# A change to a kernel

A Trainium2 kernel in Tile. Each change is traced through the code before it is run; then its result is given, and at the end why.

## The inputs

From the reference program:

~~~python
kernel_name = 'mk_flamingo_gated_d4_seqx_r8_1a2d3a'
~~~

The reference program's inputs, by name, type and shape:

~~~text
x: float32 [128, 64, 128]
ctx_768: float32 [128, 64, 96]
mask_BxS2_bk0: bool [128, 64]
mask_BxS2_bf1: bool [128, 64]
g_xattn: float32 [4]
g_ffn: float32 [4]
L0_xattn_W_q: float32 [128, 512]
L0_xattn_W_k: float32 [96, 512]
L0_xattn_W_v: float32 [96, 512]
L0_xattn_W_o: float32 [512, 128]
L0_xattn_b_o: float32 [128]
L0_ffn_sim_matrix: float32 [128, 16]
L0_ffn_gates: float32 [16]
L0_ffn_q_proj: float32 [16, 128, 64]
L0_ffn_k_proj: float32 [16, 128, 64]
L0_ffn_v_proj: float32 [16, 128, 64]
L0_ffn_o_proj: float32 [16, 64, 128]
L1_xattn_Wq: float32 [128, 512]
L1_xattn_Wk: float32 [96, 512]
L1_xattn_Wv: float32 [96, 512]
L1_xattn_Wo: float32 [512, 128]
L1_xattn_bo: float32 [128]
L1_ffn_w_freq_real: float32 [128, 128]
L1_ffn_w_freq_imag: float32 [128, 128]
L1_ffn_bias: float32 [128]
L2_xattn_Wq: float32 [128, 128]
L2_xattn_bq: float32 [128]
L2_xattn_Wk: float32 [96, 128]
L2_xattn_bk: float32 [128]
L2_xattn_Wv: float32 [96, 128]
L2_xattn_bv: float32 [128]
L2_xattn_Wo: float32 [128, 128]
L2_xattn_bo: float32 [128]
L2_ffn_gate_w: float32 [32, 128]
L2_ffn_gate_bias: float32 [32]
L2_ffn_expert_gate: float32 [32, 64, 128]
L2_ffn_expert_up: float32 [32, 64, 128]
L2_ffn_expert_down: float32 [32, 128, 64]
L2_ffn_shared_gate: float32 [128, 128]
L2_ffn_shared_up: float32 [128, 128]
L2_ffn_shared_down: float32 [128, 128]
L3_xattn_g_norm: float32 [128]
L3_xattn_null_kv: float32 [2, 64]
L3_xattn_Wq: float32 [128, 1024]
L3_xattn_Wkv: float32 [96, 2048]
L3_xattn_Wout: float32 [1024, 128]
L3_xattn_g_out: float32 [128]
L3_ffn_U1: float32 [128, 32]
L3_ffn_V1: float32 [32, 512]
L3_ffn_b1: float32 [512]
L3_ffn_U2: float32 [512, 32]
L3_ffn_V2: float32 [32, 128]
L3_ffn_b2: float32 [128]
~~~

## The kernel

This version passes the check below. Parts that the changes do not touch are left out, as marked.

~~~python
from contextlib import ExitStack
import numpy as np
import concourse.bass as bass
import concourse.tile as tile
from concourse import bass_utils, mybir
from concourse._compat import with_exitstack
F32 = mybir.dt.float32
U8 = mybir.dt.uint8
U32 = mybir.dt.uint32
AF = mybir.ActivationFunctionType
ALU = mybir.AluOpType
AX = mybir.AxisListType
P = 128
NB, SQ, DM = 128, 64, 128
DC = 96
NTOK = NB * SQ
NT = NTOK // P
NP = NT // 2
NG = NT // 4
FMAX = float(np.finfo(np.float32).max)
EPS = 1e-5
class Cols:
    def __init__(self, **widths):
        self.at, n = {}, 0
        for k, w in widths.items():
            self.at[k] = (n, n + w)
            n += w
        self.n = n
# ... lines 29 to 38 stand in the diff
    "cst": Cols(ident=128, ones=128, iota=16, tri=16, causal=128),
    "row": Cols(gx=4, gf=4, b0=128, b1=128, b1f=128, b2=128, b3f=128, gates=16, gb=32, nk=64, go=128),
}
@with_exitstack
def flamingo_kernel(ctx: ExitStack, tc: tile.TileContext, a: dict, out: bass.AP):
    nc = tc.nc
    vec, act, pool, pe = nc.vector, nc.scalar, nc.gpsimd, nc.tensor
    const = ctx.enter_context(tc.tile_pool(name="const", bufs=1))
    wpool = ctx.enter_context(tc.tile_pool(name="weights", bufs=1))
    psum = ctx.enter_context(tc.tile_pool(name="psum", bufs=1, space=bass.MemoryType.PSUM))
    def bank(name):
        return psum.tile([P, 512], F32, tag="one", name=name, bufs=4)
    def banks(name):
        return psum.tile([P, 2, 512], F32, tag="two", name=name, bufs=2)
    def views(t, key):
        return {k: t[:, lo:hi] for k, (lo, hi) in LAY[key].at.items()}
    def weights(key, queue=nc.sync):
        tag = "wx" if key.endswith("x") else "wf"
        t = wpool.tile([P, LAY[key].n], F32, tag=tag, name=f"w_{key}")
        queue.dma_start(out=t, in_=a[key])
        return views(t, key)
    def load(t, key, lo, hi, rows=slice(None)):
        nc.sync.dma_start(out=t, in_=a[key][rows, lo:hi])
    cst_t = const.tile([P, LAY["cst"].n], F32, name="cst_t")
    cst = views(cst_t, "cst")
    ident = cst["ident"]
# ... lines 65 to 67 left out
    ctxT = const.tile([DC + 1, NTOK], F32, name="ctxT")
    x_out = out.rearrange("b s c -> (b s) c").rearrange("(t p) c -> p t c", p=P)
    W = {}
# ... lines 71 to 91 left out
        for lo, hi in ((512, 1024), (1024, 2048)):
# ... lines 93 to 95 left out
        for lo, hi in ((2048, 4096), (4096, 8192)):
# ... lines 97 to 99 left out
    tg = const.tile([P, 8], F32, name="tg")
    act.activation(tg, row_t[:, 0:8], AF.Tanh)
    gbias = {}
    def gated_bias(key):
        if key not in gbias:
            n = dict(b0=0, b1=1, b1f=5, b2=2, b3f=7, go=3)[key]
            gbias[key] = const.tile([P, DM], F32, name=f"gbias_{key}")
            dve.tensor_scalar(gbias[key], row[key], tg[:, n:n + 1], None, ALU.mult)
        return gbias[key]
    nhalf = const.tile([P, 4], F32, name="nhalf")
    pool.memset(nhalf, -0.5)
    def bc(ap, axis, n):
        shape = list(ap.shape)
        shape.insert(axis, n)
        return ap.unsqueeze(axis).to_broadcast(shape)
# ... lines 115 to 128 left out
    dve, actor, gps, mat, sp = engines = [InOrder(e) for e in (vec, act, pool, pe, nc.sync)]
    def opened(name, bufs=1, side=None):
        pl = tc.tile_pool(name=name, bufs=bufs, side=side, reuse_waits="tile")
        return pl
    RIGHT = "right"
# ... lines 134 to 136 left out
        def step(self):
            if self.front:
                self.front = next(self.gen)
# ... lines 140 to 143 left out
        def __init__(self, engines, wk, late, w, off, p, name, qs, ks, mask=None, null=None, vrows=DC):
# ... lines 145 to 148 left out
        def new(self, tag, shape, bufs=1):
            return self.home.get(tag, self.wk).tile(shape, F32, tag=tag, name=f"{tag}_{self.name}", bufs=bufs)
# ... lines 151 to 205 left out
        def power(self):
            s16 = self.s.rearrange("p a r k -> p (a r) k")
            self.act.activation(s16, s16, AF.Exp)
        def divide(self):
            s16 = self.s.rearrange("p a r k -> p (a r) k")
            den, rec = self.new("den", [P, 16]), self.new("rec", [P, 16])
            self.dve.tensor_reduce(den, s16, AX.X, ALU.add)
            self.dve.reciprocal(rec, den)
            self.at = self.s if self.null is None else self.new("at", [P, 8, 2, 64])
            self.pool.tensor_tensor(self.at.rearrange("p a r k -> p (a r) k"), s16[:, :, 0:64], bc(rec, 2, 64), ALU.mult)
        def turn(self):
            self.aT = self.new("aT", [P, 2, 4, P])
            for t in range(2):
                ps = bank(f"psa_{self.name}_{t}")
                for j in range(4):
                    self.pe.transpose(ps[:, j * P:(j + 1) * P], self.at[:, t * 4 + j].rearrange("p r k -> p (r k)"), ident)
                self.act.copy(self.aT[:, t].rearrange("p j q -> p (j q)"), ps)
# ... lines 223 to 247 left out
        def new(self, tag, shape, bufs=1):
            return self.wk.tile(shape, F32, tag=tag, name=f"{tag}_{self.name}", bufs=bufs)
# ... lines 250 to 292 left out
    def cross(key, gate, bias, masked, nxt, ahead, start, mixed=False):
        yield False
        w = W[key]
        with opened(f"{key}_3") as late, opened(f"{key}_2") as wk, opened(f"{key}_1") as one:
# ... lines 297 to 302 left out
            N = [Norm(engines, wk, f"{key}_{p}") for p in range(NP)]
            xp = [x[:, 2 * p:2 * p + 2, :] for p in range(NP)]
            def norm(p, N=N, bias=bias, tag="ln_xn"):
                N[p].scaled(xp[p], tag)
                gps.tensor_tensor(xp[p], xp[p], bc(gated_bias(bias), 1, 2), ALU.add)
            def add(p):
                ps = bank(f"pso_{key}_{p}")
                H[p].project(ps)
                add_pair(p, ps, gate)
# ... lines 312 to 356 left out
    def l0_ffn(ahead):
        w = W["l0f"]
        XS = 5
        with opened("l0f_0", side=RIGHT) as fr:
# ... lines 361 to 366 left out
            dve.tensor_tensor(sq, w["sim"], w["sim"], ALU.mult)
# ... lines 368 to 377 left out
            dve.tensor_tensor(simn[:, 0:16], w["sim"], sr, ALU.mult)
            yield True
            st = [{} for _ in range(NG)]
            def small(g, tag, shape, dt=F32, bufs=1):
                st[g][tag] = wk.tile(shape, dt, tag=tag, name=f"{tag}_l0f_{g}", bufs=bufs)
                return st[g][tag]
# ... lines 384 to 386 left out
            def big(g, tag, bufs=1):
                st[g][tag] = homes[tag in FRONT].tile([P, 512], F32, tag=HOME.get(tag, tag), name=f"{tag}_l0f_{g}", bufs=bufs)
                return st[g][tag]
# ... lines 390 to 406 left out
            def norm(g):
                t0 = 4 * g
                xn = big(g, "xn").rearrange("p (t c) -> p t c", c=P)
                for t in range(4):
                    actor.activation(xn[:, t, :], x[:, t0 + t, :], AF.Identity, bias=st[g]["nb"][:, t:t + 1],
                                   scale=st[g]["rr"][:, t:t + 1])
            def transposes(g):
                xn = st[g]["xn"].rearrange("p (t c) -> p t c", c=P)
                ps = bank(f"psx_l0f_{g}")
                for t in range(4):
                    mat.transpose(ps[:, t * P:(t + 1) * P], xn[:, t, :], ident)
                actor.copy(big(g, "xT", 3), ps)
# ... lines 419 to 457 left out
            def spread(g):
# ... lines 459 to 465 left out
            def fetch(g):
                wv = st[g]["wd"].rearrange("(j r) q -> r j q", r=2)
# ... lines 468 to 484 left out
            with opened("l0f_2") as wk2, opened("l0f_wb") as wbp:
# ... lines 486 to 488 left out
                def weigh(g, c, flip):
                    xs = wk2.tile([P, 2, 512], F32, tag="xs", name=f"xs_l0f_{g}_{c}_{flip}", bufs=XS)
                    dve.tensor_tensor(xs, st[g][f"wb{c}{flip}"], bc(st[g]["xT"], 1, 2), ALU.mult)
                    st[g][f"xs{c}{flip}"] = xs
                def qkv(g, c):
# ... lines 494 to 496 left out
                    xs = [[st[g][f"xs{c}{flip}"][:, i, :] for flip in range(2)] for i in range(2)]
# ... lines 498 to 502 left out
                    for i in range(2):
                        j = 2 * c + i
                        for flip in range(2):
                            mat.matmul(acc[flip * 64:(flip + 1) * 64, 1, :], lhsT=w[("va", "vb")[flip]][:, j * 64:(j + 1) * 64],
                                       rhs=xs[i][flip], start=j == 0, stop=j == 7)
                def leave(g):
                    acc = st[g]["qkv"]
                    actor.activation(big(g, "qT")[0:64, :], acc[0:64, 0, :], AF.Copy, scale=0.125)
                    actor.copy(big(g, "kT")[0:64, :], acc[64:128, 0, :])
                    actor.copy(big(g, "vT"), acc[:, 1, :])
                def scores(g):
                    S = st[g]
                    ps = S["pss"] = bank(f"pss_l0f_{g}")
                    for t in range(4):
                        cols = slice(t * P, (t + 1) * P)
# ... lines 518 to 526 stand in the diff
                    m, den = small(g, "m", [P, 4]), small(g, "den", [P, 4])
                    dve.tensor_reduce(m, s, AX.X, ALU.max)
                    dve.tensor_scalar(m, m, -1.0, None, ALU.mult)
                    at = big(g, "at")
                    for t in range(4):
                        actor.activation(at[:, t * P:(t + 1) * P], s[:, t, :], AF.Exp, bias=m[:, t:t + 1], accum_out=den[:, t:t + 1])
                def divide(g):
                    S = st[g]
                    rec = small(g, "rec", [P, 4])
                    dve.reciprocal(rec, S["den"])
                    for t in range(4):
                        cols = slice(t * P, (t + 1) * P)
                        actor.activation(S["at"][:, cols], S["at"][:, cols], AF.Copy, scale=rec[:, t:t + 1])
                def turn(g):
                    S = st[g]
                    ps = bank(f"psa_l0f_{g}")
                    for t in range(4):
                        mat.transpose(ps[:, t * P:(t + 1) * P], S["at"][:, t * P:(t + 1) * P], ident)
                    actor.copy(big(g, "aT"), ps)
                def heads(g):
                    S = st[g]
# ... lines 548 to 554 stand in the diff
                    dve.tensor_tensor(mix, st[g][f"wb{c}0"], bc(st[g]["oT"], 1, 2), ALU.mult)
                    st[g][f"mix{c}"] = mix
                def experts(g, c):
                    if c == 0:
                        st[g]["yo"] = bank(f"psy_l0f_{g}")
                    for i in range(2):
                        j = 2 * c + i
                        mat.matmul(st[g]["yo"], lhsT=w["o"][:, j * P:(j + 1) * P], rhs=st[g][f"mix{c}"][:, i, :],
                                  start=j == 0, stop=j == 7)
                def rows(g):
                    actor.copy(big(g, "ys"), st[g]["yo"])
# ... lines 566 to 570 left out
                def add(g):
                    xs = x[:, 4 * g:4 * g + 4, :].rearrange("p t c -> p (t c)")
                    dve.scalar_tensor_tensor(xs, st[g]["psback"], tg[:, 4:5], xs, ALU.mult, ALU.add)
                    st[g].clear()
                PLAN = [
# ... lines 576 to 585 left out
                weigh(0, 0, 1)
                for i in range(NG + 2):
                    for n, (lag, f, *more) in enumerate(PLAN):
                        if 0 <= i + lag < NG:
                            f(i + lag, *more)
                        if i == n == 0:
                            router(1)
                            spread(1)
                            fetch(1)
                    if i == 1:
# ... lines 596 to 795 stand in the diff
        BIG = 3.0e38
        ahead().step()
        with opened("l2f_0", 2, RIGHT) as fr:
            homes = {True: fr}
            MAIN = ("ys",)
            st = [{} for _ in range(NG)]
            def new(g, tag, shape, dt=F32, bufs=2):
                st[g][tag] = homes[tag not in MAIN].tile(shape, dt, tag=tag, name=f"{tag}_l2f_{g}", bufs=bufs)
                return st[g][tag]
            def statistics(g):
                sts, mv = new(g, "sts", [P, 4, 6]), new(g, "mv", [P, 4, 2])
# ... lines 807 to 810 left out
                rs, rr = new(g, "rs", [P, 4]), new(g, "rr", [P, 4])
                gps.tensor_scalar(rs, mv[:, :, 1], EPS, None, ALU.add)
                gps.tensor_tensor(rr, rs, nhalf, ALU.pow)
            def norm(g):
                xn = new(g, "xn", [P, 4, P], bufs=1)
                for t in range(4):
                    dve.tensor_scalar(xn[:, t, :], x[:, 4 * g + t, :], st[g]["mv"][:, t, 0:1], st[g]["rr"][:, t:t + 1],
                                      ALU.subtract, ALU.mult)
            def transposes(g):
                ps = bank(f"psx_l2f_{g}")
                for t in range(4):
                    mat.transpose(ps[:, t * P:(t + 1) * P], st[g]["xn"][:, t, :], ident)
                actor.copy(new(g, "xT", [P, 512]), ps)
            def logits(g):
                ps = st[g]["psl"] = bank(f"psl_l2f_{g}")
                for t in range(4):
                    mat.matmul(ps[32 * t:32 * t + 32, 0:P], lhsT=w["gw"], rhs=st[g]["xT"][:, t * P:(t + 1) * P],
                               start=True, stop=True)
                actor.copy(new(g, "lgT", [P, P], bufs=1), ps[:, 0:P])
            def sigmoid(g):
                mat.transpose(st[g]["psl"][:, P:2 * P], st[g]["lgT"], ident)
                actor.activation(new(g, "sc", [P, 4, 32]).rearrange("p t e -> p (t e)"), st[g]["psl"][:, P:2 * P], AF.Sigmoid)
                gps.memset(new(g, "mk", [P, 4, 32]), 0.0)
            def groups(g):
                ch, m8, gs = new(g, "ch", [P, 4, 32]), new(g, "m8", [P, 16, 8]), new(g, "gs", [P, 4, 4])
                dve.tensor_tensor(ch, st[g]["sc"], bc(row["gb"], 1, 4), ALU.add)
                c8 = ch.rearrange("p t (g e) -> p (t g) e", e=8)
                for i in range(16):
                    dve.max(m8[:, i, :], c8[:, i, :])
# ... lines 840 to 846 stand in the diff
                dve.tensor_tensor(eq.rearrange("p t a b -> p t (a b)"), eq.rearrange("p t a b -> p t (a b)"),
                                  bc(cst["tri"], 1, 4), ALU.mult)
                dve.tensor_tensor(gt.rearrange("p t a b -> p (t a b)"), gt.rearrange("p t a b -> p (t a b)"),
                                  eq.rearrange("p t a b -> p (t a b)"), ALU.add)
                dve.tensor_reduce(rank, gt.rearrange("p t a b -> p (t a) b"), AX.X, ALU.add)
                dve.tensor_scalar(gm, rank, 2.0, None, ALU.is_lt)
            def best_experts(g):
                mk, b8, rp = st[g]["mk"], new(g, "b8", [P, 4, 8]), new(g, "rp", [P, 4, 32])
                dve.copy_predicated(mk.rearrange("p t (g e) -> p (t g) e", e=8), bc(st[g]["gm"], 2, 8),
                                    st[g]["ch"].rearrange("p t (g e) -> p (t g) e", e=8))
# ... lines 857 to 860 left out
            def shares(g):
                rp, wt, dn, rc = st[g]["rp"], new(g, "wt", [P, 4, 32]), new(g, "dn", [P, 4]), new(g, "rc", [P, 4])
                dve.tensor_scalar(rp, rp, -BIG, None, ALU.is_equal)
                dve.tensor_tensor(wt, rp, st[g]["sc"], ALU.mult)
                dve.tensor_reduce(dn, wt, AX.X, ALU.add)
                dve.tensor_scalar(dn, dn, 1e-20, None, ALU.add)
                dve.reciprocal(rc, dn)
                dve.tensor_tensor(wt, wt, bc(rc, 2, 32), ALU.mult)
                dve.tensor_scalar(wt, wt, 2.5, None, ALU.mult)
# ... lines 870 to 876 stand in the diff
                    sp.dma_start(out=wd_[:, t * P:(t + 1) * P], in_=wT[32 * t:32 * t + 32, :])
            def fetch(g):
                wv = st[g]["wd"].rearrange("(j r) q -> r j q", r=2)
                for c in range(4):
                    wb = wbp.tile([P, 4, 512], F32, tag="wb", name=f"wb_l2f_{g}_{c}")
                    for r in range(2):
                        sp.dma_start(out=wb[r * 64:(r + 1) * 64], in_=wv[r, 4 * c:4 * c + 4].partition_broadcast(64))
                    st[g]["wb", c] = wb
            def hidden(g, j):
                xT = st[g]["xT"]
                wg, wu = (w[k][:, j * P:(j + 1) * P] for k in "gu") if j < 16 else (w["sg"], w["su"])
                gu = st[g]["gu", j] = banks(f"psgu_l2f_{g}_{j}")
# ... lines 889 to 906 left out
            def leave(g):
                actor.copy(new(g, "ys", [P, 512]), st[g]["yo"])
            def rows(g):
# ... lines 910 to 912 left out
            def add(g):
                xs = x[:, 4 * g:4 * g + 4, :].rearrange("p t c -> p (t c)")
                dve.scalar_tensor_tensor(xs, st[g]["psback"], tg[:, 6:7], xs, ALU.mult, ALU.add)
                st[g].clear()
            PLAN = {
# ... lines 918 to 945 left out
    def l3_cross(ahead):
        w = W["l3x"]
        rs = (64 ** -0.5) ** 0.5
        one = ctx.enter_context(opened("l3x_0", side=RIGHT))
# ... lines 950 to 962 left out
        ps = bank("psnv")
# ... lines 964 to 970 left out
        N = [Norm(engines, one, f"l3x_{p}") for p in range(NP)]
# ... lines 972 to 1028 left out
    def l3_ffn(ahead):
        w = {}
        with opened("l3f_0", 2, RIGHT) as wk, ExitStack() as stack:
# ... lines 1032 to 1041 left out
                rs, rr = (wk.tile([P, 4], F32, tag=k, name=f"{k}_{nm}") for k in ("rs", "rr"))
# ... lines 1043 to 1048 left out
                xn = st[i]["xn", c] = wk.tile([P, 4, P], F32, tag="xn", name=f"xn_l3f_{g}")
# ... lines 1050 to 1054 left out
            def transposes(i, c):
                ps = bank(f"psx_l3f_{4 * i + c}")
                for t in range(4):
                    mat.transpose(ps[:, t * P:(t + 1) * P], st[i]["xn", c][:, t, :], ident)
                xT = st[i]["xT", c] = wk.tile([P, 512], F32, tag="xT", name=f"xT_l3f_{4 * i + c}", bufs=4)
                actor.copy(xT, ps)
# ... lines 1061 to 1084 left out
            def leave(i):
                st[i]["qT"] = wk2.tile([P, 512], F32, tag="qT", name=f"qT_l3f_{i}")
                actor.copy(st[i]["qT"], st[i]["psq"])
            def out_(i):
                for k in range(2):
                    pss = {c: bank(f"psy_l3f_{i}_{c}") for c in (2 * k, 2 * k + 1)}
                    for t in range(4):
                        cols = slice(t * P, (t + 1) * P)
                        for c in pss:
                            rows = slice(32 * c, 32 * c + 32)
                            mat.matmul(pss[c][:, cols], lhsT=st[i]["qT"][rows, cols], rhs=w["v2"][rows, :],
                                       start=True, stop=True)
                    for c in pss:
                        t0 = 16 * i + 4 * c
                        xs = x[:, t0:t0 + 4, :].rearrange("p t c -> p (t c)")
                        dve.scalar_tensor_tensor(xs, pss[c], tg[:, 7:8], xs, ALU.mult, ALU.add)
                        nc.sync.dma_start(out=x_out[:, t0:t0 + 4, :], in_=x[:, t0:t0 + 4, :])
            for n in range(-7, NG + 2):
                if n == -1:
                    w.update(W["l3f"])
                    wk2 = stack.enter_context(opened("l3f_2", 2))
# ... lines 1106 to 1123 left out
    def ahead(n):
        return lambda: layers[n + 1]
# ... lines 1126 to 1140 left out
    for k, (lo, hi) in LAY[key].at.items():
        m = _rows(np.asarray(parts[k], np.float32).reshape(-1, hi - lo))
        got.append(m)
    return np.ascontiguousarray(np.concatenate(got, axis=1))
# ... lines 1145 to 1148 left out
def _layout(i):
# ... lines 1150 to 1152 left out
    for name, key in (("m0", "mask_BxS2_bk0"), ("m1", "mask_BxS2_bf1")):
        f[name] = i[key].reshape(NT, 2, SQ).transpose(1, 0, 2).reshape(2, NT * SQ)
    f["l0x"] = _pack("l0x", q=i["L0_xattn_W_q"], k=i["L0_xattn_W_k"], v=_v_cols(i["L0_xattn_W_v"]),
                     o=_o_rows(i["L0_xattn_W_o"]))
    f["l1x"] = _pack("l1x", q=i["L1_xattn_Wq"], k=i["L1_xattn_Wk"], v=_v_cols(i["L1_xattn_Wv"]),
                     o=_o_rows(i["L1_xattn_Wo"]))
    def halves(m, flip):
        m = m.reshape(8, 2, P, -1)
        a = np.concatenate([m[:, flip, :64], m[:, 1 - flip, 64:]], axis=1)
        return a.transpose(1, 0, 2).reshape(P, -1)
    qk = np.concatenate([i["L0_ffn_q_proj"], i["L0_ffn_k_proj"]], axis=2)
# ... lines 1164 to 1178 stand in the diff
                     sg=i["L2_ffn_shared_gate"].T, su=i["L2_ffn_shared_up"].T, sd=i["L2_ffn_shared_down"].T)
    wkv, wo = i["L3_xattn_Wkv"], i["L3_xattn_Wout"]
    nk, nv = i["L3_xattn_null_kv"]
    f["l3x"] = _pack("l3x", q=i["L3_xattn_Wq"], k=wkv[:, :1024],
                     v=np.concatenate([np.concatenate([_v_cols(wkv[:, c:c + 512]) for c in (1024, 1536)], axis=1),
                                       np.tile(nv, 16)[None]]),
                     o=np.concatenate([_o_rows(wo[c:c + 512]) for c in (0, 512)], axis=1),
                     gn=i["L3_xattn_g_norm"][:, None], nv=np.concatenate([nv, nv])[:, None])
    f["l3f"] = _pack("l3f", u1=i["L3_ffn_U1"], v1=np.tile(i["L3_ffn_V1"], (4, 1)),
                     u2=i["L3_ffn_U2"].reshape(4, P, 32).transpose(1, 0, 2).reshape(P, -1),
                     v2=np.tile(i["L3_ffn_V2"], (4, 1)), b1=i["L3_ffn_b1"].reshape(4, P).T)
    f["cst"] = _pack("cst", ident=np.eye(P), ones=np.ones((P, P)), iota=np.tile(np.arange(16), (P, 1)),
                     tri=np.tile(np.tril(np.ones((4, 4)), -1).reshape(1, 16), (P, 1)),
                     causal=np.kron(np.eye(2), np.tril(np.ones((SQ, SQ)))))
    vecs = dict(gx=i["g_xattn"], gf=i["g_ffn"], b0=i["L0_xattn_b_o"], b1=i["L1_xattn_bo"], b1f=i["L1_ffn_bias"],
                b2=i["L2_xattn_bo"], b3f=i["L3_ffn_b2"], gates=i["L0_ffn_gates"], gb=i["L2_ffn_gate_bias"],
# ... lines 1195 to 1209 left out
~~~

## The check

Each version is built for the chip and then run in the instruction-level simulator with its race detector on. The run must end, and the outputs must be finite and agree with the reference within bounds. A version can fail by a data race, a semaphore race, a deadlock, NaN or inf, wrong values, a read of memory that it has not written, or a refusal by the build. The simulator fills memory that was never written with NaN and refuses most reads of bytes that still belong to an earlier tile. Tile gives a tile its slot at its first write; tiles of one tag take their slots in the order in which the code first writes them, while other ready work may be reordered; a deadlock over slots is found when the kernel is built.

## Change 1, to the kernel above

~~~diff
--- before.py
+++ after.py
@@ -29,10 +29,10 @@
 XA = dict(q=512, k=512, v=512, o=512)
 LAY = {
     "l0x": Cols(**XA),
-    "l0f": Cols(qa=8 * 128, qb=8 * 128, va=8 * 64, vb=8 * 64, o=8 * 128, sim=16, st=128),
+    "l0f": Cols(qa=8 * 128, qb=8 * 128, va=8 * 64, vb=8 * 64, o=8 * 128, sim=16, st=64),
     "l1x": Cols(**XA),
     "l1f": Cols(re=128, im=128, dc=128, ds=128, dn=128),
-    "l2x": Cols(q=128, k=128, v=128, o=128, bq=1, bd=4),
+    "l2x": Cols(q=128, k=128, v=128, o=128, bq=1, bd=4, hot=62, ex=128, own=4),
     "l2f": Cols(gw=32, g=2048, u=2048, d=2048, sg=128, su=128, sd=128),
     "l3x": Cols(q=1024, k=1024, v=1024, o=1024, gn=1, nv=1),
     "l3f": Cols(u1=32, v1=512, u2=128, v2=128, b1=4),
@@ -518,9 +518,9 @@
                         mat.matmul(ps[:, cols], lhsT=S["qT"][0:64, cols], rhs=S["kT"][0:64, cols], start=True, stop=True)
                     ps = bank(f"psvd_l0f_{g}")
                     for t in range(4):
-                        cols = slice(t * P, (t + 1) * P)
-                        mat.matmul(ps[:, cols], lhsT=S["vT"][:, cols], rhs=w["st"], start=True, stop=True)
-                    actor.copy(big(g, "vd"), ps)
+                        mat.matmul(ps[:, t * 64:(t + 1) * 64], lhsT=S["vT"][:, t * P:(t + 1) * P], rhs=w["st"],
+                                   start=True, stop=True)
+                    actor.copy(big(g, "vd")[:, 0:256], ps[:, 0:256])
                 def softmax(g):
                     S = st[g]
                     dve.copy_predicated(s, bc(causal, 1, 4), S["pss"].rearrange("p (t k) -> p t k", k=P))
@@ -548,7 +548,9 @@
                     ps = bank(f"pso_l0f_{g}")
                     for t in range(4):
                         cols = slice(t * P, (t + 1) * P)
-                        mat.matmul(ps[:, cols], lhsT=S["vd"][:, cols], rhs=S["aT"][:, cols], start=True, stop=True)
+                        for half in range(2):
+                            mat.matmul(ps[half * 64:(half + 1) * 64, cols], lhsT=S["vd"][:, t * 64:(t + 1) * 64],
+                                       rhs=S["aT"][:, cols], start=True, stop=True)
                     actor.copy(big(g, "oT"), ps)
                 def mixed(g, c):
                     mix = wk2.tile([P, 2, 512], F32, tag="xs", name=f"mix_l0f_{g}_{c}", bufs=XS)
@@ -596,200 +598,216 @@
                         W["l1x"] = weights("l1x", sp)
     def l2_cross(ahead):
         stack = ExitStack()
-        with opened("l2x_0", 2, RIGHT) as wk:
-            w_t = wk.tile([P, LAY["l2x"].n], F32, name="w_l2x", bufs=1)
-            load(w_t, "l2x", 0, LAY["l2x"].n)
-            w = views(w_t, "l2x")
-            bqs = wk.tile([P, 1], F32, name="bqs", bufs=1)
-            dve.tensor_scalar(bqs, w["bq"], 8 ** -0.5, None, ALU.mult)
-            v = wk.tile([P, 4, 4, 2, 32], F32, name="vz", bufs=1)
-            gps.memset(v, 0.0)
-            hot = wk.tile([P, 2, 32], F32, name="hot_v", bufs=1)
-            gps.memset(hot, 0.0)
+        keep = ctx.enter_context(opened("l2x_v", 1, RIGHT))
+        early, late = ExitStack(), ExitStack()
+        wk = early.enter_context(opened("l2x_0", 2, RIGHT))
+        w_t = keep.tile([P, LAY["l2x"].n], F32, name="w_l2x")
+        load(w_t, "l2x", 0, LAY["l2x"].n)
+        w = views(w_t, "l2x")
+        bqs = wk.tile([P, 1], F32, name="bqs", bufs=1)
+        dve.tensor_scalar(bqs, w["bq"], 8 ** -0.5, None, ALU.mult)
+        v = keep.tile([P, 4, 4, 2, 32], F32, name="vz")
+        gps.memset(v, 0.0)
+        hot = [w["hot"][:, 30 - 2 * a:62 - 2 * a] for a in range(8)]
+        wv = w["v"].rearrange("p (c r d) -> p r c d", r=2, d=8)
+        yield True
+        cm = wk.tile([DC + 1, NB], F32, name="cm", bufs=1)
+        for c in range(4):
+            b0 = slice(c * NB // 4, (c + 1) * NB // 4)
+            dve.tensor_reduce(cm[:, b0], ctxT[:, c * NTOK // 4:(c + 1) * NTOK // 4].rearrange("p (b k) -> p b k", k=SQ),
+                              AX.X, ALU.add)
+            yield True
+        dve.tensor_scalar(cm, cm, 1.0 / SQ, None, ALU.mult)
+        ps = bank("psvm")
+        mat.matmul(ps[:, 0:NB], lhsT=w["v"][0:DC + 1, :], rhs=cm, start=True, stop=True)
+        vmT = keep.tile([P, NB], F32, name="vmT")
+        actor.copy(vmT, ps[:, 0:NB])
+        yield True
+        sg, su = [{} for _ in range(NG)], [{} for _ in range(NP)]
+        def small(g, tag, shape):
+            sg[g][tag] = wk.tile(shape, F32, tag=tag, name=f"{tag}_l2x_{g}")
+            return sg[g][tag]
+        def statistics(g):
+            sts, mv = small(g, "sts", [P, 4, 6]), small(g, "mv", [P, 4, 2])
+            for t in range(4):
+                dve.bn_stats(sts[:, t, :], x[:, 4 * g + t, :])
+            for t in range(4):
+                dve.bn_aggr(mv[:, t, :], sts[:, t, :])
+            rs, rr, nb = small(g, "rs", [P, 4]), small(g, "rr", [P, 4]), small(g, "nb", [P, 4])
+            gps.tensor_scalar(rs, mv[:, :, 1], EPS, None, ALU.add)
+            gps.tensor_tensor(rr, rs, nhalf, ALU.pow)
+            gps.tensor_tensor(nb, mv[:, :, 0], rr, ALU.mult)
+            gps.tensor_scalar(nb, nb, -1.0, None, ALU.mult)
+        def norm(g):
+            xn = sg[g]["xn"] = wk.tile([P, 4, P], F32, tag="xn", name=f"xn_l2x_{g}", bufs=1)
+            for t in range(4):
+                actor.activation(xn[:, t, :], x[:, 4 * g + t, :], AF.Identity, bias=sg[g]["nb"][:, t:t + 1],
+                                 scale=sg[g]["rr"][:, t:t + 1])
+            xs = x[:, 4 * g:4 * g + 4, :]
+            gps.tensor_tensor(xs, xs, bc(gated_bias("b2"), 1, 4), ALU.add)
+        def transposes(g):
+            ps = bank(f"psx_l2x_{g}")
+            for t in range(4):
+                mat.transpose(ps[:, t * P:(t + 1) * P], sg[g]["xn"][:, t, :], ident)
+            xT = sg[g]["xT"] = wk.tile([P, 512], F32, tag="xT", name=f"xT_l2x_{g}", bufs=1)
+            actor.copy(xT, ps)
+        def qk(g):
+            ps = bank(f"psq_l2x_{g}")
+            mat.matmul(ps, lhsT=w["q"], rhs=sg[g]["xT"], start=True, stop=True)
+            qT = sg[g]["q"] = wk.tile([P, 512], F32, tag="qT", name=f"qT_l2x_{g}")
+            actor.activation(qT, ps, AF.Identity, bias=bqs, scale=8 ** -0.5)
+            ps = bank(f"psk_l2x_{g}")
+            mat.matmul(ps, lhsT=w["k"][0:DC + 1, :], rhs=ctxT[:, g * 512:(g + 1) * 512], start=True, stop=True)
+            kT = sg[g]["k"] = wk.tile([P, 512], F32, tag="kT", name=f"kT_l2x_{g}")
+            actor.copy(kT, ps)
+        def spread(u):
+            for t in range(2):
+                q0 = (u % 2) * 256 + t * P
+                kb = su[u]["kb", t] = wk.tile([P, 2, 4, SQ], F32, tag="kb", name=f"kb_l2x_{u}_{t}")
+                gps.tensor_tensor(kb, bc(sg[u // 2]["k"][:, q0:q0 + P].rearrange("p (b k) -> p b k", k=SQ), 2, 4),
+                                  bc(bc(w["bd"], 1, 2), 3, SQ), ALU.mult)
+        def scores(u):
+            su[u]["sc"] = sc = [banks(f"sc_l2x_{u}_{i}") for i in range(2)]
+            for t in range(2):
+                q0 = (u % 2) * 256 + t * P
+                for b in range(2):
+                    for c in range(4):
+                        rows = slice(32 * c, 32 * c + 32)
+                        mat.matmul(sc[c // 2][b * 64:(b + 1) * 64, c % 2, t * 256:(t + 1) * 256],
+                                   lhsT=sg[u // 2]["q"][rows, q0 + b * SQ:q0 + (b + 1) * SQ],
+                                   rhs=su[u]["kb", t][rows, b].rearrange("p h k -> p (h k)"), start=True, stop=True)
+        def count(u, i):
+            actor.activation(junk, su[u]["sc"][i].rearrange("p c k -> p (c k)"), AF.Exp,
+                             accum_out=cnt[:, 2 * u + i:2 * u + i + 1])
+        def clamp(u, i):
+            if "s" not in su[u]:
+                su[u]["s"] = wk2.tile([P, 2, 16, SQ], F32, tag="s", name=f"s_l2x_{u}", bufs=3)
+            dve.tensor_scalar(
+                su[u]["s"][:, :, 8 * i:8 * i + 8, :].rearrange("p t (c h) k -> p c t (h k)", h=4),
+                su[u]["sc"][i].rearrange("p c (t k) -> p c t k", t=2), 10000.0, -10000.0, ALU.min, ALU.max)
+        def largest(u):
+            su[u]["m"] = wk2.tile([P, 32], F32, tag="m", name=f"m_l2x_{u}")
+            dve.tensor_reduce(su[u]["m"], su[u]["s"].rearrange("p t h k -> p (t h) k"), AX.X, ALU.max)
+        def less(u, t):
+            s = su[u]["s"]
+            gps.tensor_tensor(s[:, t], s[:, t], bc(su[u]["m"][:, 16 * t:16 * t + 16], 2, SQ), ALU.subtract)
+        def power(u, t):
+            s = su[u]["s"][:, t].rearrange("p h k -> p (h k)")
+            actor.activation(s, s, AF.Exp)
+        def values(u):
+            ps = bank(f"psv_l2x_{u}")
+            for b in range(4):
+                b0 = u * 256 + b * SQ
+                for r in range(2):
+                    mat.matmul(ps[r * 64:(r + 1) * 64, b * 64:(b + 1) * 64], lhsT=ctxT[:, b0:b0 + SQ],
+                               rhs=wv[0:DC + 1, r], start=True, stop=True)
+            su[u]["psv"] = ps
+        def place(u):
+            ps = su[u]["psv"]
             for r in range(2):
+                rows = slice(r * 64, r * 64 + 64)
+                flat = v[rows].rearrange("p b c j m -> p (b c j m)")
                 for j in range(2):
-                    gps.memset(hot[r * 64:(r + 1) * 64, j, 16 * j + 8 * r:16 * j + 8 * r + 8], 1.0)
-            wv = w["v"].rearrange("p (c r d) -> p r c d", r=2, d=8)
-            yield True
-            cm = wk.tile([DC + 1, NB], F32, name="cm", bufs=1)
-            for c in range(4):
-                b0 = slice(c * NB // 4, (c + 1) * NB // 4)
-                dve.tensor_reduce(cm[:, b0], ctxT[:, c * NTOK // 4:(c + 1) * NTOK // 4].rearrange("p (b k) -> p b k", k=SQ),
-                                  AX.X, ALU.add)
-                yield True
-            dve.tensor_scalar(cm, cm, 1.0 / SQ, None, ALU.mult)
-            ps = bank("psvm")
-            mat.matmul(ps[:, 0:NB], lhsT=w["v"][0:DC + 1, :], rhs=cm, start=True, stop=True)
-            vmT0 = wk.tile([P, NB], F32, name="vmT0", bufs=1)
-            actor.copy(vmT0, ps[:, 0:NB])
-            yield True
-            sg, su = [{} for _ in range(NG)], [{} for _ in range(NP)]
-            def small(g, tag, shape):
-                sg[g][tag] = wk.tile(shape, F32, tag=tag, name=f"{tag}_l2x_{g}")
-                return sg[g][tag]
-            def statistics(g):
-                sts, mv = small(g, "sts", [P, 4, 6]), small(g, "mv", [P, 4, 2])
-                for t in range(4):
-                    dve.bn_stats(sts[:, t, :], x[:, 4 * g + t, :])
-                for t in range(4):
-                    dve.bn_aggr(mv[:, t, :], sts[:, t, :])
-                rs, rr, nb = small(g, "rs", [P, 4]), small(g, "rr", [P, 4]), small(g, "nb", [P, 4])
-                gps.tensor_scalar(rs, mv[:, :, 1], EPS, None, ALU.add)
-                gps.tensor_tensor(rr, rs, nhalf, ALU.pow)
-                gps.tensor_tensor(nb, mv[:, :, 0], rr, ALU.mult)
-                gps.tensor_scalar(nb, nb, -1.0, None, ALU.mult)
-            def norm(g):
-                xn = sg[g]["xn"] = wk.tile([P, 4, P], F32, tag="xn", name=f"xn_l2x_{g}", bufs=1)
-                for t in range(4):
-                    actor.activation(xn[:, t, :], x[:, 4 * g + t, :], AF.Identity, bias=sg[g]["nb"][:, t:t + 1],
-                                     scale=sg[g]["rr"][:, t:t + 1])
-                xs = x[:, 4 * g:4 * g + 4, :]
-                gps.tensor_tensor(xs, xs, bc(gated_bias("b2"), 1, 4), ALU.add)
-            def transposes(g):
-                ps = bank(f"psx_l2x_{g}")
-                for t in range(4):
-                    mat.transpose(ps[:, t * P:(t + 1) * P], sg[g]["xn"][:, t, :], ident)
-                xT = sg[g]["xT"] = wk.tile([P, 512], F32, tag="xT", name=f"xT_l2x_{g}", bufs=1)
-                actor.copy(xT, ps)
-            def qk(g):
-                ps = bank(f"psq_l2x_{g}")
-                mat.matmul(ps, lhsT=w["q"], rhs=sg[g]["xT"], start=True, stop=True)
-                qT = sg[g]["q"] = wk.tile([P, 512], F32, tag="qT", name=f"qT_l2x_{g}")
-                actor.activation(qT, ps, AF.Identity, bias=bqs, scale=8 ** -0.5)
-                ps = bank(f"psk_l2x_{g}")
-                mat.matmul(ps, lhsT=w["k"][0:DC + 1, :], rhs=ctxT[:, g * 512:(g + 1) * 512], start=True, stop=True)
-                kT = sg[g]["k"] = wk.tile([P, 512], F32, tag="kT", name=f"kT_l2x_{g}")
-                actor.copy(kT, ps)
-            def spread(u):
-                for t in range(2):
-                    q0 = (u % 2) * 256 + t * P
-                    kb = su[u]["kb", t] = wk.tile([P, 2, 4, SQ], F32, tag="kb", name=f"kb_l2x_{u}_{t}")
-                    gps.tensor_tensor(kb, bc(sg[u // 2]["k"][:, q0:q0 + P].rearrange("p (b k) -> p b k", k=SQ), 2, 4),
-                                      bc(bc(w["bd"], 1, 2), 3, SQ), ALU.mult)
-            def scores(u):
-                su[u]["sc"] = sc = [banks(f"sc_l2x_{u}_{i}") for i in range(2)]
-                for t in range(2):
-                    q0 = (u % 2) * 256 + t * P
-                    for b in range(2):
+                    o0 = 48 * j + 8 * r
+                    dve.tensor_copy(flat.rearrange("p (n m) -> p n m", m=64)[:, :, o0:o0 + 8],
+                                    ps[rows, 0:256].rearrange("p (n j d) -> p n j d", j=2, d=8)[:, :, j, :])
+        def turn(u, t):
+            aT = su[u]["aT", t] = wk2.tile([P, 8, P], F32, tag="aT", name=f"aT_l2x_{u}_{t}")
+            for i in range(2):
+                ps = bank(f"psa_l2x_{u}_{t}_{i}")
+                for j in range(4):
+                    h = 2 * (4 * i + j)
+                    mat.transpose(ps[:, j * P:(j + 1) * P],
+                                  su[u]["s"][:, t, h:h + 2, :].rearrange("p h k -> p (h k)"), ident)
+                copy = dve.tensor_copy if t == i == 1 else actor.copy
+                copy(aT[:, 4 * i:4 * i + 4, :].rearrange("p j q -> p (j q)"), ps)
+        def heads(u):
+            ps = su[u]["o"] = bank(f"pso_l2x_{u}")
+            for t in range(2):
+                for b in range(2):
+                    for j in range(2):
                         for c in range(4):
-                            rows = slice(32 * c, 32 * c + 32)
-                            mat.matmul(sc[c // 2][b * 64:(b + 1) * 64, c % 2, t * 256:(t + 1) * 256],
-                                       lhsT=sg[u // 2]["q"][rows, q0 + b * SQ:q0 + (b + 1) * SQ],
-                                       rhs=su[u]["kb", t][rows, b].rearrange("p h k -> p (h k)"), start=True, stop=True)
-            def count(u, i):
-                actor.activation(junk, su[u]["sc"][i].rearrange("p c k -> p (c k)"), AF.Exp,
-                                 accum_out=cnt[:, 2 * u + i:2 * u + i + 1])
-            def clamp(u, i):
-                if "s" not in su[u]:
-                    su[u]["s"] = wk2.tile([P, 2, 16, SQ], F32, tag="s", name=f"s_l2x_{u}", bufs=3)
-                dve.tensor_scalar(
-                    su[u]["s"][:, :, 8 * i:8 * i + 8, :].rearrange("p t (c h) k -> p c t (h k)", h=4),
-                    su[u]["sc"][i].rearrange("p c (t k) -> p c t k", t=2), 10000.0, -10000.0, ALU.min, ALU.max)
-            def largest(u):
-                su[u]["m"] = wk2.tile([P, 32], F32, tag="m", name=f"m_l2x_{u}")
-                dve.tensor_reduce(su[u]["m"], su[u]["s"].rearrange("p t h k -> p (t h) k"), AX.X, ALU.max)
-            def less(u, t):
-                s = su[u]["s"]
-                gps.tensor_tensor(s[:, t], s[:, t], bc(su[u]["m"][:, 16 * t:16 * t + 16], 2, SQ), ALU.subtract)
-            def power(u, t):
-                s = su[u]["s"][:, t].rearrange("p h k -> p (h k)")
-                actor.activation(s, s, AF.Exp)
-            def values(u):
-                ps = bank(f"psv_l2x_{u}")
-                for b in range(4):
-                    b0 = u * 256 + b * SQ
-                    for r in range(2):
-                        mat.matmul(ps[r * 64:(r + 1) * 64, b * 64:(b + 1) * 64], lhsT=ctxT[:, b0:b0 + SQ],
-                                   rhs=wv[0:DC + 1, r], start=True, stop=True)
-                su[u]["psv"] = ps
-            def place(u):
-                ps = su[u]["psv"]
-                for r in range(2):
-                    rows = slice(r * 64, r * 64 + 64)
-                    flat = v[rows].rearrange("p b c j m -> p (b c j m)")
-                    for j in range(2):
-                        o0 = 48 * j + 8 * r
-                        dve.tensor_copy(flat.rearrange("p (n m) -> p n m", m=64)[:, :, o0:o0 + 8],
-                                        ps[rows, 0:256].rearrange("p (n j d) -> p n j d", j=2, d=8)[:, :, j, :])
-            def turn(u, t):
-                aT = su[u]["aT", t] = wk2.tile([P, 8, P], F32, tag="aT", name=f"aT_l2x_{u}_{t}")
-                for i in range(2):
-                    ps = bank(f"psa_l2x_{u}_{t}_{i}")
-                    for j in range(4):
-                        h = 2 * (4 * i + j)
-                        mat.transpose(ps[:, j * P:(j + 1) * P],
-                                      su[u]["s"][:, t, h:h + 2, :].rearrange("p h k -> p (h k)"), ident)
-                    actor.copy(aT[:, 4 * i:4 * i + 4, :].rearrange("p j q -> p (j q)"), ps)
-            def heads(u):
-                ps = su[u]["o"] = bank(f"pso_l2x_{u}")
+                            mat.matmul(ps[32 * c:32 * c + 32, t * P + b * 64:t * P + b * 64 + 64],
+                                       lhsT=v[:, 2 * t + b, c, j, :],
+                                       rhs=su[u]["aT", t][:, 2 * c + j, b * 64:(b + 1) * 64],
+                                       start=j == 0, stop=j == 1)
+            for a in range(8):
                 for t in range(2):
                     for b in range(2):
-                        for j in range(2):
-                            for c in range(4):
-                                mat.matmul(ps[32 * c:32 * c + 32, t * P + b * 64:t * P + b * 64 + 64],
-                                           lhsT=v[:, 2 * t + b, c, j, :],
-                                           rhs=su[u]["aT", t][:, 2 * c + j, b * 64:(b + 1) * 64],
-                                           start=j == 0, stop=j == 1)
-                for t in range(2):
-                    for j in range(2):
-                        for c in range(4):
-                            mat.matmul(ps[32 * c:32 * c + 32, 256 + t * P:256 + (t + 1) * P],
-                                       lhsT=hot[:, j, :], rhs=su[u]["aT", t][:, 2 * c + j, :], start=j == 0, stop=j == 1)
-            def divide(u):
-                rec = wk2.tile([P, 256], F32, tag="rec", name=f"rec_l2x_{u}", bufs=1)
-                dve.reciprocal(rec, su[u]["o"][:, 256:512])
-                dve.tensor_tensor(oT[:, u * 256:(u + 1) * 256], su[u]["o"][:, 0:256], rec, ALU.mult)
-                su[u].clear()
-            PLAN = [
-                ("u", 0, count, 0), ("u", 0, clamp, 1), ("u", 0, clamp, 0), ("u", 0, count, 1),
-                ("u", -3, heads), ("g", 3, qk), ("u", -1, power, 0), ("u", -1, power, 1),
-                ("u", -2, values), ("u", -2, turn, 0), ("u", 1, scores), ("u", -2, turn, 1), ("g", 4, transposes),
-                ("u", 0, largest), ("u", 0, less, 0), ("u", 0, less, 1), ("u", -2, place), ("u", 2, spread),
-                ("u", -3, divide), ("g", 6, statistics), ("g", 5, norm),
-            ]
-            def period(i):
-                for kind, lag, f, *more in PLAN:
-                    n = i + lag
-                    if 0 <= n < NP and (kind == "u" or n % 2 == 0):
-                        f(n if kind == "u" else n // 2, *more)
-            for i in range(-6, -1):
-                period(i)
-                yield i < -2
-            one = stack.enter_context(opened("l2x_1"))
-            W["l3x"] = weights("l3x")
-            oT = one.tile([P, NTOK], F32, name="oT_all")
-            cnt = one.tile([P, NT], F32, name="cnt")
-            vmT = one.tile([P, NB], F32, name="vmT")
-            actor.copy(vmT, vmT0)
-            wo = one.tile([P, P], F32, name="wo_l2x")
-            actor.copy(wo, w["o"])
-            with opened("l2x_2", 2, RIGHT) as wk2:
-                junk = wk2.tile([P, 1024], mybir.dt.bfloat16, name="junk", bufs=1)
-                for i in range(-1, NP + 3):
-                    period(i)
-        good = one.tile([P, NT], F32, name="good")
-        dve.tensor_tensor(good, cnt, cnt, ALU.is_equal)
-        tot = one.tile([P, 1], F32, name="tot")
-        dve.tensor_reduce(tot, good, AX.X, ALU.add)
-        ps = bank("psnan")
-        mat.matmul(ps[:, 0:1], lhsT=cst["ones"], rhs=tot, start=True, stop=True)
-        bad = one.tile([P, 1], U8, name="bad")
-        dve.tensor_scalar(bad, ps[:, 0:1], float(P * NT), None, ALU.is_lt)
-        psf = {}
-        for n in range(NG // 2 + 1):
-            if n < NG // 2:
-                og = oT[:, n * 1024:(n + 1) * 1024]
-                dve.copy_predicated(og.rearrange("p (b q) -> p b q", q=SQ), bc(bad.to_broadcast([P, 16]), 2, SQ),
-                                    bc(vmT[:, 16 * n:16 * n + 16], 2, SQ))
-                psf[n] = banks(f"psf_{n}")
-                for t in range(8):
-                    mat.matmul(psf[n][:, t // 4, t % 4 * P:(t % 4 + 1) * P], lhsT=og[:, t * P:(t + 1) * P], rhs=wo,
-                               start=True, stop=True)
-            if n >= 1:
-                xs = x[:, 8 * n - 8:8 * n, :].rearrange("p t c -> p (t c)")
-                dve.scalar_tensor_tensor(xs, psf.pop(n - 1).rearrange("p k c -> p (k c)"), tg[:, 2:3], xs, ALU.mult, ALU.add)
-                ahead().step()
-                ahead().step()
+                        c0 = 64 * t + 32 * b
+                        mat.matmul(ps[c0:c0 + 32, 256:320], lhsT=hot[a],
+                                   rhs=su[u]["aT", t][:, a, b * 64:(b + 1) * 64], start=a == 0, stop=a == 7)
+        def invert(u):
+            rec = wk2.tile([P, SQ], F32, tag="rec", name=f"rec_l2x_{u}", bufs=1)
+            dve.reciprocal(rec, su[u]["o"][:, 256:320])
+            own = su[u]["own"] = wk2.tile([P, 4, SQ], F32, tag="own", name=f"own_l2x_{u}", bufs=1)
+            gps.tensor_tensor(own, bc(rec, 1, 4), bc(w["own"], 2, SQ), ALU.mult)
+        def expand(u):
+            mat.matmul(su[u]["o"][:, 256:512], lhsT=w["ex"], rhs=su[u]["own"].rearrange("p a q -> p (a q)"),
+                       start=True, stop=True)
+        def divide(u):
+            cols = slice(u * 256, (u + 1) * 256)
+            actor.copy(oT[:, cols], su[u]["o"][:, 256:512])
+            dve.tensor_tensor(oT[:, cols], su[u]["o"][:, 0:256], oT[:, cols], ALU.mult)
+            su[u].clear()
+        PLAN = [
+            ("u", 0, count, 0), ("u", 0, clamp, 1), ("u", 0, clamp, 0), ("u", 0, count, 1),
+            ("u", -3, heads), ("u", -3, invert), ("g", 3, qk), ("u", -1, power, 0), ("u", -1, power, 1),
+            ("u", -2, values), ("u", -2, turn, 0), ("u", 1, scores), ("u", -2, turn, 1), ("u", -3, expand), ("g", 4, transposes),
+            ("u", 0, largest), ("u", 0, less, 0), ("u", 0, less, 1), ("u", -2, place), ("u", 2, spread),
+            ("u", -3, divide), ("g", 6, statistics), ("g", 5, norm),
+        ]
+        def period(i):
+            for kind, lag, f, *more in PLAN:
+                n = i + lag
+                if 0 <= n < NP and (kind == "u" or n % 2 == 0):
+                    f(n if kind == "u" else n // 2, *more)
+        for i in range(-6, -1):
+            period(i)
+            yield i < -2
+        one = stack.enter_context(opened("l2x_1"))
+        W["l3x"] = weights("l3x")
+        oT = one.tile([P, NTOK], F32, name="oT_all")
+        cnt = one.tile([P, NT], F32, name="cnt")
+        wk2 = late.enter_context(opened("l2x_2", 2))
+        junk = wk2.tile([P, 1024], mybir.dt.bfloat16, name="junk", bufs=1)
+        for i in range(-1, NP):
+            period(i)
+        early.close()
+        bad, psf = one.tile([P, 1], U8, name="bad"), {}
+        def check():
+            good, tot = one.tile([P, NT], F32, name="good"), one.tile([P, 1], F32, name="tot")
+            dve.tensor_tensor(good, cnt, cnt, ALU.is_equal)
+            dve.tensor_reduce(tot, good, AX.X, ALU.add)
+            ps = bank("psnan")
+            mat.matmul(ps[:, 0:1], lhsT=cst["ones"], rhs=tot, start=True, stop=True)
+            dve.tensor_scalar(bad, ps[:, 0:1], float(P * NT), None, ALU.is_lt)
+        def leave(g):
+            og = oT[:, g * 512:(g + 1) * 512]
+            dve.copy_predicated(og.rearrange("p (b q) -> p b q", q=SQ), bc(bad.to_broadcast([P, 8]), 2, SQ),
+                                bc(vmT[:, 8 * g:8 * g + 8], 2, SQ))
+            psf[g] = bank(f"psf_{g}")
+            for t in range(4):
+                cols = slice(t * P, (t + 1) * P)
+                mat.matmul(psf[g][:, cols], lhsT=og[:, cols], rhs=w["o"], start=True, stop=True)
+        def add(g):
+            xs = x[:, 4 * g:4 * g + 4, :].rearrange("p t c -> p (t c)")
+            dve.scalar_tensor_tensor(xs, psf.pop(g), tg[:, 2:3], xs, ALU.mult, ALU.add)
+        def groups(lo, hi):
+            for g in range(lo, hi):
+                if g < NG:
+                    leave(g)
+                if 0 <= g - 2 < NG:
+                    add(g - 2)
+                    ahead().step()
+        check()
+        period(NP)
+        groups(0, 5)
+        period(NP + 1)
+        groups(5, 10)
+        period(NP + 2)
+        groups(10, NG + 2)
+        late.close()
         stack.close()
     def l2_ffn(ahead):
         w = W["l2f"]
@@ -840,7 +858,8 @@
                 dve.tensor_tensor(gs.rearrange("p t g -> p (t g)"), m8[:, :, 0], m8[:, :, 1], ALU.add)
             def best_groups(g):
                 gs = st[g]["gs"]
-                gt, eq, rank = new(g, "gt", [P, 4, 4, 4]), new(g, "eq", [P, 4, 4, 4]), new(g, "rank", [P, 16])
+                gt, eq = (new(g, k, [P, 4, 4, 4], bufs=1) for k in ("gt", "eq"))
+                rank = new(g, "rank", [P, 16])
                 gm = new(g, "gm", [P, 16], U8)
                 dve.tensor_tensor(gt, bc(gs, 2, 4), bc(gs, 3, 4), ALU.is_gt)
                 dve.tensor_tensor(eq, bc(gs, 2, 4), bc(gs, 3, 4), ALU.is_equal)
@@ -870,7 +889,7 @@
             def spread(g):
                 ps = bank(f"pswt_l2f_{g}")
                 mat.transpose(ps[:, 0:P], st[g]["wt"].rearrange("p t e -> p (t e)"), ident)
-                wT = new(g, "wT", [P, P], bufs=1)
+                wT = new(g, "lgT", [P, P], bufs=1)
                 actor.copy(wT, ps[:, 0:P])
                 wd_ = st[g]["wd"] = dr.tile([32, 512], F32, tag="wrow", name=f"wrow_l2f_{g}")
                 for t in range(4):
@@ -1164,15 +1183,21 @@
     f["l0f"] = _pack("l0f", qa=halves(qk, 0), qb=halves(qk, 1),
                      va=halves(i["L0_ffn_v_proj"], 0), vb=halves(i["L0_ffn_v_proj"], 1),
                      o=i["L0_ffn_o_proj"].reshape(8, P, P).transpose(1, 0, 2).reshape(P, -1),
-                     sim=i["L0_ffn_sim_matrix"], st=np.tile(np.eye(64), (2, 2)))
+                     sim=i["L0_ffn_sim_matrix"], st=np.tile(np.eye(64), (2, 1)))
     n = np.arange(P)
     ang = 2 * np.pi * (np.outer(n, n) % P) / P
     f["l1f"] = _pack("l1f", re=i["L1_ffn_w_freq_real"], im=i["L1_ffn_w_freq_imag"],
                      dc=np.cos(ang), ds=np.sin(ang), dn=-np.cos(ang))
+    ones, heads = np.zeros((2, 64, 62)), np.zeros((32, P))
+    for r in range(2):
+        ones[r, :, [30 + r, 46 + r]] = 1
+    for h in range(16):
+        heads[h, 8 * h:8 * h + 8] = 1
     f["l2x"] = _pack("l2x", q=i["L2_xattn_Wq"],
                      k=np.concatenate([i["L2_xattn_Wk"], i["L2_xattn_bk"][None]]),
                      v=np.concatenate([i["L2_xattn_Wv"], i["L2_xattn_bv"][None]]), o=i["L2_xattn_Wo"],
-                     bq=i["L2_xattn_bq"][:, None], bd=np.tile(np.repeat(np.eye(4), 8, axis=0), (4, 1)))
+                     bq=i["L2_xattn_bq"][:, None], bd=np.tile(np.repeat(np.eye(4), 8, axis=0), (4, 1)),
+                     hot=ones.reshape(P, 62), ex=np.tile(heads, (4, 1)), own=np.repeat(np.eye(4), 32, axis=0))
     f["l2f"] = _pack("l2f", gw=i["L2_ffn_gate_w"].T,
                      g=i["L2_ffn_expert_gate"].reshape(2048, P).T, u=i["L2_ffn_expert_up"].reshape(2048, P).T,
                      d=i["L2_ffn_expert_down"].transpose(0, 2, 1).reshape(16, P, P).transpose(1, 0, 2).reshape(P, -1),
~~~

### Trace

1. The diff, in order.
 - `LAY`: `st` goes from 128 to 64 columns. `l2x` gains `hot=62, ex=128, own=4`.
 - l0_ffn `scores`/`heads`: `vd` is 64 wide per tile, and the output is written in two 64-partition halves.
 - `l2_cross`: pool `l2x_v` is kept by `ctx`. `l2x_0` closes early, and `l2x_2` opens on the other side.
 - Denominators take 64 columns of the `o` bank and are expanded by a matmul. One psa copy moves to DVE.
 - The tail: output projections use single banks (`psf_{g}`, tag "one"), and the last three periods are interleaved with `groups`.
 - l2_ffn: `gt`/`eq` get bufs=1, and `wT` shares tag `lgT`.
 - Packing of `st`, `hot`, `ex`, `own`.

2. Does the narrow `st` keep the l0 values? `st=np.tile(np.eye(64), (2, 1))` is [128, 64], which matches `st=64`. The matmul gives `vd` as 128 tokens by 64, the sum of the two halves of `vT`; before, the same 64 columns stood twice. `heads` writes `ps[half * 64:(half + 1) * 64, cols]` for both halves with lhsT [128, 64], K=128, starting at partitions 0 and 64. Each group is one start/stop matmul, and the two halves lie in their own quadrants. `big(g, "vd")[:, 0:256]` is all that is read: t=3 reads 192:256. The values agree.

3. Do the `hot` slices pick the right rows? `ones[r, :, [30 + r, 46 + r]] = 1` sets columns 30+r and 46+r on half r. Slice a begins at 30-2a, so the ones fall at m = 2a+r and 16+2a+r. For a=0 the range is 30:62, for a=3 24:56, for a=7 16:48; all lie within 62. Half r of `aT[:, a]` holds head 2a+r, so row m<16 collects the sum of head m, and rows 16 to 31 repeat it. No denominator row is zero, since every head has its maximum subtracted before Exp.

4. Do the accumulation groups disturb each other's written-bits? In the first loop of `heads`, quadrant c has one group open at a time, j=0 then j=1. In the a-loop, `c0 = 64 * t + 32 * b` gives 0, 32, 64, 96, one open group per quadrant. The Trainium skill's PSUM page states that `first_mm` clears bits over bank × written quadrants and leaves data, so columns 0:256, already complete, survive. All matmuls have K=128, so no two row tiles meet in the bank.

5. Does `expand` restore the old layout? `own[p, a, q] = rec[p, q]` only for p//32 == a, with a = 2t+b. `ex` row 32i+h is one on columns 8h..8h+7 for h<16 and zero for rows 16 to 31, whose `rec` is finite. Column a*64+q equals t*128+b*64+q, the query column of the numerators. Feature row 32c+16j+8r+d is 8*head+d, which fits. GpSimd reads only SBUF there. `expand` overwrites 256:512 after `reciprocal` has read 256:320, a dependency on the same tile. `divide` has one PSUM input per DVE instruction. Legal and right.

6. Are new names written before they are read? `w_t` is loaded whole with `load(w_t, "l2x", 0, LAY["l2x"].n)`, so `hot`, `ex`, `own` and `o` arrive by that DMA. `vmT` is written by `actor.copy` into `keep` and read in `leave`. `bad` is written in `check()`, whose input `cnt` is complete after i=31 (NP=32), the last trip having count(31, 0) and count(31, 1). `early.close()` follows i=31; later periods touch only su, `keep`, `wk2` and `one`. `power(31)` at i=32 uses `s` from `wk2`. Closed.

7. Does each `leave` read finished columns of `oT`? After `period(32)`, divide(29) has filled up to column 7680; groups 0 to 4 read up to 2560, and 5 to 9 up to 5120. Groups 10 to 15 come after divide(31), and g=15 reads up to 8192. Closed.

8. How many "one" banks are live in the tail? `bank` has `tag="one"`, `bufs=4`. `check()` takes psnan and frees it. `period(32)`: heads(29) takes o; values(30) takes psv; turn(30) uses the remaining two in succession; place(30) and divide(29) free psv and o. Peak four, feasible in program order.

9. `groups(0, 5)` by hand:
 - g=0: leave 0.
 - g=1: leave 1.
 - g=2: leave 2, add 0.
 - g=3: leave 3, add 1.
 - g=4: leave 4, add 2.
 
 So psf_3 and psf_4 are still unread; add(3) and add(4) stand in `groups(5, 10)`, after `period(33)`. Two of the four banks stay taken.

10. `period(33)` on top of that: heads(30) takes a third bank, freed by divide(30) at the end. values(31) takes the fourth, freed by `place(31)`. Next is `turn(31, 0)`, whose first transpose needs a fifth bank. Can one be freed before it?
 - psf_3 and psf_4 need `dve.scalar_tensor_tensor` in add(3) and add(4), later on DVE.
 - o needs expand(30), which stands behind both turns on the PE, and then divide(30).
 - psv needs `place(31)` on DVE. In the PLAN it stands after ("u", -2, turn, 1), whose last copy is now `copy = dve.tensor_copy if t == i == 1`. That copy waits for transposes of `psa_l2x_31_1_1`, themselves behind the stalled one.

11. Might the scheduler lift place(31) or add(3) ahead? The engines are `[InOrder(e) for e in (vec, act, pool, pe, nc.sync)]`, and `dve`, `mat` and `actor` are those wrappers. The body of `InOrder` is left out; by its name each engine keeps the written order. Then DVE's copy stands before both place(31) and add(3), the PE waits for a slot, and the cycle is closed: transpose → free bank → place or add → DVE copy → transpose. Without that ordering, place(31) would be ready early and the build could go on.

12. Was this present before? The old tail ran `period` to NP+2 with no psf open and used `banks("psf_…")` from tag "two", so `period` met four banks. The change moved the projections to tag "one" and left two open across a period that needs three. `groups(5, 10)` also leaves psf_8 and psf_9 open, but `period(34)` has only o, which fits.

13. Remaining places. `gt`/`eq` with bufs=1 are consumed within `best_groups`. `lgT` for wT has its last reader in the same `spread`; the l2_ffn PLAN is left out, so its interleaving cannot be checked. The space total cannot be formed. In `opened` order, `late` closes before `stack`, and `early` before the next layer is stepped in `groups`.

14. Weighing: the arithmetic holds. The one fault is the bank count in `period(33)`, five "one" tiles needed with four slots, which depends on no data and on engine order alone. The forecast is a deadlock over PSUM slots, found at the build, with the unseen `InOrder` body as the doubt.

Verdict before the run: it deadlocks (chance of passing: 8 in 100).

### Result

The version deadlocked.

~~~text
DeadlockException: Deadlock detected!
Tile w_l3f_24601 (needed by I-24602, InstDMACopy from kernel.py::58) is waiting for a slot of tag 'wf' of pool 'weights' (bufs=1); all of that tag's slots are held by w_l2f_8956.
Tile psa_l2x_31_0_0_19773 (needed by I-19774, InstMatmult from kernel.py::124) is waiting for a slot of tag 'one' of pool 'psum' (bufs=4); all of that tag's slots are held by psf_3_19669, psf_4_19681, pso_l2x_30_19694, psv_l2x_31_19763.
If the tiles on a line above must be live at the same time, raise bufs= for their tag or give some of them another tag.
  line 1231, in kernel: with tile.TileContext(nc) as tc:
~~~

## Trying a fix

Steps 9 to 11 found it. The second tile line shows turn(31, 0) lacking a fifth slot of 'one' beside psf_3, psf_4, pso_l2x_30 and psv_l2x_31. The repair must free psv first: moving place ahead of both turns does so and keeps the interleaving.

~~~diff
--- before.py
+++ after.py
@@ -754,6 +754,6 @@
             ("u", 0, count, 0), ("u", 0, clamp, 1), ("u", 0, clamp, 0), ("u", 0, count, 1),
             ("u", -3, heads), ("u", -3, invert), ("g", 3, qk), ("u", -1, power, 0), ("u", -1, power, 1),
-            ("u", -2, values), ("u", -2, turn, 0), ("u", 1, scores), ("u", -2, turn, 1), ("u", -3, expand), ("g", 4, transposes),
-            ("u", 0, largest), ("u", 0, less, 0), ("u", 0, less, 1), ("u", -2, place), ("u", 2, spread),
+            ("u", -2, values), ("u", -2, place), ("u", -2, turn, 0), ("u", 1, scores), ("u", -2, turn, 1), ("u", -3, expand), ("g", 4, transposes),
+            ("u", 0, largest), ("u", 0, less, 0), ("u", 0, less, 1), ("u", 2, spread),
             ("u", -3, divide), ("g", 6, statistics), ("g", 5, norm),
         ]
~~~

In period(33), place(31) needs only values(31) and the earlier heads(30), the last reader of vz. It frees psv before turn(31, 0), so the peak stays at four. period(34) has no turn. In earlier periods place still follows heads and waits on no later work. The wf line is likely a consequence. Remaining risks are banks held by unseen steps of the next layer and an unknown space total. Chance of passing: 82 in 100.

The patched version passed the check.

The run confirms that freeing psv before the turns is enough, and that the w_l3f line needed no repair of its own; the patched version was not run on a chip. The patch cures the fault and keeps every part of the change, giving up only `place`'s later turn on `dve`. "must free psv first" is false: add(3) and add(4) before `period(NP + 1)` would free two banks. heads(30) is the last reader of vz only up to place(31); heads(31) reads it later.

## Why change 1 failed

The rule comes from the code: tag "one" has `bufs=4`, and a bank is freed only after its last reader, so some holder's last reader must be able to run before the transpose that wants the next bank. Before the change, every period ended before the projections began, and those drew on `banks`, tag "two", so no period shared its four banks with them.

On a chip. The build stops while the instructions are being ordered, so no program exists and nothing reaches a chip.

The trace in hindsight. Steps 9 to 11 decided it, and they hold.

Step 6 is false in "later periods touch only su, `keep`, `wk2` and `one`": values(30) and values(31) also read `ctxT`, and the turns read `ident`, both from the pool `const`, besides PSUM banks. None of these is in the closed `l2x_0`, so its conclusion stands.

Step 11 rested on the left-out `InOrder` body; the deadlock, and its end once `place` was written earlier, fit its reading. Steps 2 to 5 on arithmetic and the points that step 13 left open, the `lgT` sharing and the space total, are borne out by the patched version, which keeps those lines and passed.

To carry over. When a software-pipelined loop's last periods are interleaved with a second pipeline drawing on the same PSUM tag, count the banks the second leaves open at each seam, add the period's own, and check that a holder can be released before the next bank is needed in engine order.
